# A change to a kernel

A Trainium2 kernel in raw Bass. Each change is traced through the code before it is run; then its result is given, and at the end why.

## The inputs

From the reference program:

~~~python
kernel_name = 'mk_xattn_ffn_d1_seqx_r4_3e3110'
~~~

The reference program's inputs, by name, type and shape:

~~~text
x: float32 [1, 2048, 256]
ctx_1024: float32 [1, 1601, 256]
L0_xattn_Wq: float32 [256, 256]
L0_xattn_bq: float32 [256]
L0_xattn_Wk: float32 [256, 256]
L0_xattn_bk: float32 [256]
L0_xattn_Wv: float32 [256, 256]
L0_xattn_bv: float32 [256]
L0_xattn_Wo: float32 [256, 256]
L0_xattn_bo: float32 [256]
L0_ffn_W_in: float32 [256, 1024]
L0_ffn_b_in: float32 [1024]
L0_ffn_W_out: float32 [1024, 256]
L0_ffn_b_out: float32 [256]
~~~

## The kernel

This version passes the check below. Parts that the changes do not touch are left out, as marked.

~~~python
import concourse.bass as bass
from concourse import mybir
from contextlib import ExitStack
import numpy as np
T = 2048
TC = 1601
D = 256
FF = 1024
NA, NB = 128, 16
NS, NG, NJ = 64, 16, 4
NM = 32
TOPK = int(2 * np.log(T))
AF = TC // NB
NC = 112
def shape_tables():
    a, b = np.arange(NA), np.arange(NB)
    F = np.zeros((NA, NS, 2))
    for s in range(NS):
        F[:, s, 0] = np.cos(2 * np.pi * ((s * a) % NA) / NA)
        F[:, s, 1] = -np.sin(2 * np.pi * ((s * a) % NA) / NA)
    F[:, 0, 1] = 1.0 - 2.0 * (a % 2)
    U = np.zeros((NS, NM, NB, 2))
    V = np.zeros((NS, NM, NB, 2))
    sign = np.ones((NS, NM))
    for s in range(NS):
        for m in range(NM):
            k, part = m // 2, m % 2
            if s:
                f, w = s + NA * k, 2
            elif k == 0:
                f, w, part, src = (T // 2) * part, 1, 0, 0
            elif k < 8:
                f, w, src = NA * k, 2, 0
            else:
                f, w, src = NA // 2 + NA * (k - 8), 2, 1
            th = 2 * np.pi * ((f * b) % T) / T
            c, n = np.cos(th), -np.sin(th)
            if s:
                U[s, m, :, 0], U[s, m, :, 1] = (c, -n) if part == 0 else (n, c)
            else:
                U[s, m, :, src] = c if part == 0 else n
            V[s, m] = U[s, m] * w / T
            if part:
                sign[s, m] = 1.0 if f > T // 2 else -1.0
    P = V * (sign / D)[:, :, None, None]
    UR, UI, W = np.zeros_like(U), np.zeros_like(U), np.zeros_like(V)
    for m in range(NM):
        UR[:, m], UI[:, m] = U[:, m - m % 2], U[:, m - m % 2 + 1]
        W[:, m] = -V[:, m + 1] if m % 2 == 0 else V[:, m - 1]
# ... lines 50 to 55 stand in the diff
        "F": F.reshape(NA, 128),
        "IB": np.tile(np.concatenate([ind[:, 1].ravel(), ind[:, 0].ravel(), ind[0, :, :].ravel()])[None], (128, 1)),
# ... lines 58 to 73 stand in the diff
        at[k] = (pos, pos + x.shape[1])
        pos += x.shape[1]
    return np.concatenate(list(out.values()), 1).astype(np.float32), at
def build(nc, x, ctx_in, wqT, wkT, wvT, wo, winT, wout, cols, rows, tab, out, at):
    f32, bf16, f16 = mybir.dt.float32, mybir.dt.bfloat16, mybir.dt.float16
    ALU, ACT, AX = mybir.AluOpType, mybir.ActivationFunctionType, mybir.AxisListType
    MAGIC = 12582912.0
    TAKEN = -3.3e38
    NCONST = tab.shape[1]
    es = ExitStack()
    with es:
# ... lines 85 to 90 left out
        xh = slot(2)
        xt = slot(3)
        BU = slot(4, 2048).rearrange("p (g c) -> p g c", g=NG)
        NM_ = slot(4, 2048, 2048).rearrange("p (g c) -> p g c", g=NG)
        BUT = slot(6, 2048).rearrange("p (g c) -> p g c", g=NG)
        MIX = slot(6, 2048, 2048).rearrange("p (g c) -> p g c", g=NG)
        ct = slot(5)
        steps = slot(4, 2048, 2048)
        yn = slot(6)
        qt = slot(7)
# ... lines 101 to 107 left out
        def sb(name, shape, dt=f32):
            return es.enter_context(nc.sbuf_tensor(name, shape, dt))
        tabs = sb("tabs", [128, NCONST])
        def tb(name, p=128):
            return tabs[0:p, at[name][0]:at[name][1]]
        def tb3(name):
            return tb(name).rearrange("p (g c) -> p g c", g=NG)
        wqT_s, wkT_s, wvT_s, wo_s = (slot(6, 512, 512 * i).rearrange("p (h n) -> p h n", h=2) for i in range(4))
        wqk, wvo = sb("wqk", [128, 2, D]), sb("wvo", [128, 2, D])
        dcr = sb("dcr", [128, 2, 32])
        qrow = sb("qrow", [1, 32])
        bvo = sb("bvo", [128, D])
        bvb = slot(6, 256, 2304).rearrange("p (h n) -> p h n", h=2)
        winq = sb("winq", [128, 2, FF], bf16)
        woutq = sb("woutq", [128, 8, D], f16)
        colv = sb("colv", [128, 16])
        rowv = sb("rowv", [128, D])
        scr = sb("scr", [128, 4, 1024])
        scr16 = scr[:].rearrange("p n c -> p (n c)").bitcast(mybir.dt.int16)\
                      .rearrange("p (n c two) -> p n c two", n=4, two=2)[:, :, :, 0]
        winq_t = wraw[:, 0:1024].bitcast(bf16).rearrange("p (f d) -> p f d", f=8)
        wtmp = scr[:, 3, 0:2 * D].rearrange("p (n c) -> p n c", n=2)
# ... lines 130 to 138 stand in the diff
            return sm[0:p, sq[0] - n:sq[0]]
        eps, one, posM, negM, mhalf, ve = *(small(1) for _ in range(5)), small(4)
        wqb = small(2)
        st = small(96).rearrange("p (b k) -> p b k", b=NB)
# ... lines 143 to 149 stand in the diff
        cand = scr[0:NB, 2, 0:256]
        left = scr[0:NB, 2, 256:256 + 128]
        left2 = scr[:, 2, 512:512 + 256]
        r1, r2 = small(16), small(16)
        wx, wm, wom = small(8), small(8), small(8)
        rf, hrf, wg, rwg = small(8), small(8), small(1), small(1)
        ss1, ss2 = small(8), small(8)
        ym, hm, am, yb, hb = small(4), small(17), small(1), small(1), small(1)
        ysc, hsc, sc1, sc2 = small(1), small(1), small(8), small(1)
        a1, a2, a3 = small(1, 1), small(1, 1), small(1, 1)
        ones = sb("ones", [128, 128])
        inv = sb("inv", [1, 128])
        identb = sb("identb", [128, 128], bf16)
        ps = es.enter_context(nc.psum_tensor("ps", [128, 8, 512], f32))
        def sem(name):
            return es.enter_context(nc.semaphore(name))
        names = ("ld_F ld_ib ld_wqk ld_tab ld_wv ld_win ld_wout ld_col ld_row "
                 "pe dve_link act_link pool_const bu_ready z_a z_d bt_zero x2b_ready nz_ready "
                 "xh_a xh_d steps_1 steps_ready dc_zero qt_ready wqk_ready wqb_ready dc_ready wvo_ready bvo_ready bvb_ready gram_a gram_d ab_ready own_ready "
                 "ss1_ready ss2_ready wt_ready woutq_ready mean_ready cand_ready v16_ready ex_ready eq_ready wn_ready "
                 "w1_ready vh_ready mix_ready bt_ready w2_ready nm_ready os_a os_d tr_a x2_ready sd_ready "
# ... lines 171 to 173 left out
        S = {n: sem(n) for n in names}
        ld_ctx = [sem(f"ld_ctx{i}") for i in range(4)]
        ld_half = [sem(f"ld_half{i}") for i in range(2)]
        ld_xs = [sem(f"ld_x{i}") for i in range(4)]
# ... lines 178 to 186 stand in the diff
            order += [("IV", i), ("TR", i + 2)]
        order += [("IV", 6), ("IV", 7), ("WB", 0), ("WB", 1)]
        for i in range(0, 8, 2):
            order += [("TY", i), ("TY", i + 1), ("HT", 1 + i // 2)]
        order += [("AM1", 0), ("AM2", 0), ("HT", 5)]
        order += [("M1", i) for i in range(8)] + [("WG1", 0)] + [("M1", i) for i in range(8, 16)] + [("WG2", 0)]
        order += [("M1", i) for i in range(16, 32)] + [("HT", 6), ("HM1", 0), ("HM2", 0), ("HT", 7)]
        order += [("M2", i) for i in range(8)]
        nth = {u: n for n, u in enumerate(order)}
        emptied = {
            "HT": lambda i: [],
            "CD": lambda i: [(S["ct_ready"], i + 1)],
            "GG": lambda i: [(S["wqk_ready"], 1)],
            "SM": lambda i: [(S["dc_ready"], 1)],
            "XD": lambda i: [(S["xt_a" if i % 2 == 0 else "xt_d"], i // 2 + 1)],
            "QP": lambda i: [(S["qt_ready"], i + 1)],
# ... lines 203 to 209 stand in the diff
            "MX": lambda i: [(S["mix_ready"], i + 1)],
            "WG1": lambda i: [(S["wg_ready"], 1)],
            "WG2": lambda i: [(S["rf_ready"], 1)],
            "WB": lambda i: [(S["winq_ready"], i + 1)],
            "TM": lambda i: [(S["cand_ready"], 1)],
            "BC": lambda i: [(S["v16_ready"], 1)],
            "EQ": lambda i: [(S["wn_ready"], 1)],
            "W1": lambda i: [(S["w1_ready"], 1)],
            "W2": lambda i: [(S["w2_ready"], 2)],
# ... lines 219 to 239 left out
        def bank(stage, i):
            return ps[:, nth[stage, i] % 8, :]
        def filled(eng, stage, i):
            eng.wait_ge(S["pe"], nth[stage, i] + 1)
        def take_bank(pe, stage, i):
            n = nth[stage, i]
            if n >= 8:
                prev, k = order[n - 8]
                for s, v in emptied[prev](k):
                    pe.wait_ge(s, v)
            return bank(stage, i)
        block = es.enter_context(nc.Block())
        @block.sync
        def _(sp):
            c3 = ctx_in.rearrange("(a b) d -> a (b d)", b=NB)
            sp.dma_start(tb("F"), tab[:, at["F"][0]:at["F"][1]]).then_inc(S["ld_F"], 16)
# ... lines 256 to 261 left out
            sp.dma_start(tb("IB"), tab[:, at["IB"][0]:at["IB"][1]]).then_inc(S["ld_ib"], 16)
# ... lines 263 to 265 left out
            sp.dma_start(wvT_s, wvT.rearrange("(h p) n -> p h n", p=128)).then_inc(S["ld_wv"], 16)
            sp.dma_start(wo_s, wo.rearrange("(h p) n -> p h n", p=128)).then_inc(S["ld_wv"], 16)
            sp.dma_start(tabs[:, at["UT"][0]:NCONST], tab[:, at["UT"][0]:NCONST]).then_inc(S["ld_tab"], 16)
            sp.dma_start(rowv[:], rows[0:1, :].to_broadcast([128, D])).then_inc(S["ld_row"], 16)
# ... lines 270 to 287 left out
        def _(pool):
# ... lines 289 to 294 left out
            g.memset(ones[:], 1.0).then_inc(S["ones_ready"], 1)
# ... lines 296 to 303 left out
            g.memset(qrow[:], 0.0).then_inc(S["dc_zero"], 1)
            g.memset(BU, 0.0).then_inc(S["pool_const"], 1)
            pool.wait_ge(S["ld_ib"], 16)
            s4 = steps.rearrange("p (s b r) -> p b s r", b=NB, r=2)
            g.tensor_copy(s4[:, 1:NB], tb("IB")[:, 0:128].rearrange("p (s r) -> p s r", r=2).unsqueeze(1).to_broadcast([128, NB - 1, NS, 2]))\
             .then_inc(S["steps_1"], 1)
            g.tensor_copy(s4[:, 0], tb("IB")[:, 128:256].rearrange("p (s r) -> p s r", r=2)).then_inc(S["steps_ready"], 1)
            pool.wait_ge(S["ld_tab"], 16)
            g.tensor_copy(identb[:], tb("I")).then_inc(S["identb_ready"], 1)
# ... lines 313 to 319 left out
            for k in range(3):
# ... lines 321 to 329 left out
                g.tensor_scalar(nmr[:, q], nmr[:, q], -1.0, None, ALU.mult).then_inc(S["rs2_ready"], 1)
                pool.wait_ge(S["rs2_ready"], k + 1)
                b = 4 * k + 3
                g.tensor_scalar(yn[:, 256 * b:256 * b + 256], xs[:, 256 * b:256 * b + 256], rs[:, b:b + 1], nmr[:, b:b + 1],
                                ALU.mult, ALU.add).then_inc(S["y_p"], 1)
            pool.wait_ge(S["ld_row"], 16)
            pool.wait_ge(S["yq_ready"], 4)
            g.tensor_tensor(x3, x3, rowv[:].unsqueeze(1).to_broadcast([128, NB, D]), ALU.add).then_inc(S["x2b_ready"], 1)
            pool.wait_ge(S["hsc_ready"], 1)
            for n in POOL_ROUNDS:
                pool.wait_ge(S["hq_ready"], n - 3)
                g.tensor_scalar(scr[:, n % 4, :], piece(H, n), hsc, MAGIC, ALU.mult, ALU.add).then_inc(S["hu_p"], 1)
# ... lines 342 to 349 left out
        def _(act):
            a = nc.scalar
            linked = [0]
            def link(ins_):
                linked[0] += 1
                ins_.then_inc(S["act_link"], 1)
                act.wait_ge(S["act_link"], linked[0])
# ... lines 357 to 359 left out
            for i in range(8):
                filled(act, "CD", i)
                a.copy(spread(ct, i % 2, i // 2), bank("CD", i).rearrange("p (b s r) -> p b s r", b=4, r=2)).then_inc(S["ct_ready"], 1)
            x3 = xs.rearrange("p (b d) -> p b d", b=NB)
            xh3 = xh.rearrange("p (b d) -> p b d", b=NB)
            y3 = yn.rearrange("p (b d) -> p b d", b=NB)
            filled(act, "GG", 0)
            a.copy(wqk[:].rearrange("p h n -> p (h n)"), bank("GG", 0)).then_inc(S["wqk_ready"], 1)
            filled(act, "SM", 0)
            sm_ = bank("SM", 0)
            a.copy(wqb, sm_[:, 0:2]).then_inc(S["wqb_ready"], 1)
            act.wait_ge(S["dc_zero"], 1)
            for k in range(2):
                a.mul(dcr[:, k, 0:32:2], sm_[:, 2 + k:3 + k].to_broadcast([128, NB]), float(NA))
            a.mul(qrow[0:1, 0:32:2], sm_[0:1, 4:5].to_broadcast([1, NB]), float(NA)).then_inc(S["dc_ready"], 1)
# ... lines 375 to 384 left out
            act.wait_ge(S["ld_tab"], 16)
            for j in range(NJ):
                q = slice(32 * j, 32 * j + 32)
                a.copy(BU[q, :, q], tb3("UT")[q]).then_inc(S["bu_ready"], 1)
            for i in range(0, 8, 2):
                filled(act, "XD", i)
                a.copy(spread(xt, 0, i // 2), bank("XD", i).rearrange("p (b s r) -> p b s r", b=4, r=2)).then_inc(S["xt_a"], 1)
            win3 = wraw[:, 0:2048].rearrange("p (f d) -> p f d", f=8)
            wou3 = wraw[:, 2048:4096].rearrange("p (f d) -> p f d", f=8)
            def quantise(w3, scales, to, f):
                for k in range(2):
                    ins_ = a.activation(wtmp[:, k], w3[:, f + k, :], ACT.Identity, bias=posM, scale=scales[:, f + k:f + k + 1])
                link(ins_)
                for k in range(2):
                    ins_ = a.activation(to[:, f + k, :], wtmp[:, k], ACT.Identity, bias=negM)
                link(ins_)
                return ins_
            filled(act, "WVO", 0)
            a.copy(wvo[:].rearrange("p h n -> p (h n)"), bank("WVO", 0)).then_inc(S["wvo_ready"], 1)
            filled(act, "BVO", 0)
            a.copy(bvo[:], bank("BVO", 0)[:, 0:D]).then_inc(S["bvo_ready"], 1)
            filled(act, "GR", 0)
            a.copy(gram[:, 0:8, :], bank("GR", 0)[:, 0:256].rearrange("p (g c) -> p g c", g=8)).then_inc(S["gram_a"], 1)
            act.wait_ge(S["ss1_ready"], 1)
            for f in range(0, 8, 2):
                quantise(win3, ss1, winq_t, f)
            a.copy(warm[:, 1:2], one).then_inc(S["wt_ready"], 1)
            act.wait_ge(S["bt_zero"], 1)
            for j in range(NJ):
# ... lines 414 to 425 stand in the diff
                for i in units:
                    filled(act, "MX", i)
                    a.copy(MIX[:, 4 * i:4 * i + 4, :].rearrange("p g c -> p (g c)"), bank("MX", i)).then_inc(S["mix_ready"], 1)
            def place(h):
                act.wait_ge(S["nm_c"], h + 1)
                gs = slice(8 * h, 8 * h + 8)
                for j in (0, 1):
                    q = slice(32 * j, 32 * j + 32)
                    ins_ = a.copy(NM_[q, gs, q], pr1[q, gs])
# ... lines 435 to 438 left out
            for i in range(0, 8, 2):
                if i == 4:
                    mixed(2, 3)
                filled(act, "OO", i)
                ins_ = a.copy(spectrum(0, i // 2), bank("OO", i).rearrange("p (s b r) -> p b s r", b=NB, r=2))
# ... lines 444 to 449 left out
            def transposed(k):
                for i in (2 * k, 2 * k + 1):
                    filled(act, "TY", i)
                    a.copy(qt.rearrange("p (h t) -> p h t", h=2)[:, :, 256 * i:256 * i + 256],
                           bank("TY", i).rearrange("p (h t) -> p h t", h=2)).then_inc(S["yt_ready"], 1)
# ... lines 455 to 459 left out
            def turned(i):
                filled(act, "TR", i)
                a.copy(ct[:, 512 * i:512 * i + 512], bank("TR", i)).then_inc(S["tr_a"], 1)
# ... lines 463 to 468 left out
            for i in range(2):
                filled(act, "WB", i)
                a.copy(winq[:, i, :], bank("WB", i).bitcast(bf16)).then_inc(S["winq_ready"], 1)
# ... lines 472 to 482 left out
            yt3 = qt.rearrange("p (h t) -> p h t", h=2)
# ... lines 484 to 489 left out
            for n in range(32):
                c, f = n // 8, n % 8
                filled(act, "M1", n)
                a.activation(H[:, f, 512 * c:512 * c + 512], bank("M1", n), ACT.Gelu,
                             bias=colv[:, 6 + f:7 + f], scale=sc1[:, f:f + 1]).then_inc(S["h_ready"], 1)
            act.wait_ge(S["hsc_ready"], 1)
            def rounded(n):
                if n >= 4:
                    act.wait_ge(S["hq_ready"], n - 3)
                a.activation(scr[:, n % 4, :], piece(H, n),
# ... lines 500 to 511 left out
        def _(dve):
            v = nc.vector
            linked = [0]
            def link(ins_):
                linked[0] += 1
                ins_.then_inc(S["dve_link"], 1)
# ... lines 518 to 536 stand in the diff
                for b in range(8 * k + 6, 8 * k + 8):
                    ins_ = v.tensor_scalar(xh3[:, b, :], x3[:, b, :], mv[:, b, 0:1], rs[:, b:b + 1], ALU.subtract, ALU.mult)
                ins_.then_inc(S["xh_d"], 1)
            dve.wait_ge(S["ld_col"], 16)
            v.tensor_copy(bvb, colv[:, 4:6].unsqueeze(2).to_broadcast([128, 2, 128])).then_inc(S["bvb_ready"], 1)
# ... lines 542 to 550 left out
            def projected(i):
                h, c = i // 4, i % 4
                filled(dve, "QP", i)
                v.scalar_tensor_tensor(out=qt[:, h * 2048 + c * 512:h * 2048 + c * 512 + 512], in0=steps[:, 512 * c:512 * c + 512],
                                       scalar=wqb[:, h:h + 1], in1=bank("QP", i), op0=ALU.mult, op1=ALU.add).then_inc(S["qt_ready"], 1)
# ... lines 556 to 574 left out
            link(v.tensor_reduce(wx, win3, AX.X, ALU.max, apply_absolute_value=True))
            link(v.tensor_scalar(wx, wx, 1e-8, None, ALU.max))
            link(v.reciprocal(ss1, wx))
            v.tensor_scalar(ss1, ss1, 127.0, None, ALU.mult).then_inc(S["ss1_ready"], 1)
            for k in range(1, 8, 2):
# ... lines 580 to 590 stand in the diff
            link(v.tensor_scalar(wom, wom, 1e-8, None, ALU.max))
# ... lines 592 to 607 stand in the diff
            tm = bank("TM", 0)[0:NB, 0:128]
            link(v.max(m16[:, 0:8], tm))
            link(v.match_replace(left, m16[:, 0:8], tm, TAKEN))
# ... lines 611 to 617 stand in the diff
            link(v.match_replace(left2, v16[:, 0:8], bc, TAKEN))
            v.max(v16[:, 8:16], left2).then_inc(S["v16_ready"], 1)
            dve.wait_ge(S["v16_ready"], 1)
            last_v = v16[:, TOPK - 1:TOPK]
            link(v.tensor_scalar(eq, mean, last_v, None, ALU.is_equal))
# ... lines 623 to 639 stand in the diff
                gs = slice(8 * h, 8 * h + 8)
                v.tensor_tensor(pr1[:, gs], w2[:, gs], tb3("UR")[:, gs], ALU.mult)
                v.tensor_tensor(pr2[:, gs], w2[:, gs], tb3("UI")[:, gs], ALU.mult).then_inc(S["w2_ready"], 1)
                dve.wait_ge(S["w2_ready"], h + 1)
                v.tensor_reduce(r1[:, gs], pr1[:, gs], AX.X, ALU.add)
                link(v.tensor_reduce(r2[:, gs], pr2[:, gs], AX.X, ALU.add))
                v.tensor_tensor(pr1[:, gs], tb3("V")[:, gs], r1[:, gs].unsqueeze(2).to_broadcast([128, 8, 32]), ALU.mult)
                link(v.tensor_tensor(pr2[:, gs], tb3("W")[:, gs], r2[:, gs].unsqueeze(2).to_broadcast([128, 8, 32]), ALU.mult))
                v.tensor_tensor(pr1[:, gs], pr1[:, gs], pr2[:, gs], ALU.add).then_inc(S["nm_c"], 1)
                dve.wait_ge(S["nm_c"], h + 1)
                for j in (2, 3):
# ... lines 651 to 659 stand in the diff
                if i == 1:
                    ins_.then_inc(S["z_d"], 1)
                    dve.wait_ge(S["z_d"], 1)
                    ins_ = v.tensor_scalar(constant_bin(1), constant_bin(1), colv[:, 15:16], None, ALU.add)
                ins_.then_inc(S["os_d"], 1)
            y3 = yn.rearrange("p (b d) -> p b d", b=NB)
            def statistics(k):
                for i in (2 * k, 2 * k + 1):
                    filled(dve, "IV", i)
                    v.tensor_tensor(xs[:, 512 * i:512 * i + 512], bank("IV", i), xs[:, 512 * i:512 * i + 512], ALU.add)\
# ... lines 670 to 682 left out
            def normalise(k):
                for b in range(4 * k + ACT_SHARE[k], 4 * k + 4):
                    ins_ = v.tensor_scalar(y3[:, b, :], x3[:, b, :], mv[:, b, 0:1], rs[:, b:b + 1], ALU.subtract, ALU.mult)
                ins_.then_inc(S["y_d"], 1)
            def largest(k):
# ... lines 688 to 692 left out
                return v.tensor_reduce(ym[:, k:k + 1], y3[:, 4 * k:4 * k + 4, :].rearrange("p b d -> p (b d)"), AX.X,
# ... lines 694 to 704 left out
            v.reduce_max(am, ym, AX.X).then_inc(S["am_ready"], 1)
            filled(dve, "AM1", 0)
            v.reduce_max(a2, bank("AM1", 0)[0:1, 0:128], AX.X).then_inc(S["a1_ready"], 1)
            filled(dve, "AM2", 0)
            link(v.tensor_scalar(yb, bank("AM2", 0)[:, 0:1], 1e-8 / 32767.0, None, ALU.max))
# ... lines 710 to 713 left out
            def y_round(c):
                v.tensor_scalar(scr[:, c, :].rearrange("p (h t) -> p h t", h=2), yt3[:, :, 512 * c:512 * c + 512],
                                ysc, MAGIC, ALU.mult, ALU.add).then_inc(S["yu_ready"], 1)
# ... lines 717 to 724 left out
            v.tensor_scalar(sc1, wx, yb, None, ALU.mult).then_inc(S["ysc_ready"], 1)
# ... lines 726 to 729 left out
            for n in range(16):
                c, f = n // 4, 2 * (n % 4)
                if n == 4:
                    filled(dve, "WG1", 0)
                    v.reduce_max(a1, bank("WG1", 0)[0:1, 0:128], AX.X).then_inc(S["wg_ready"], 1)
                if n == 8:
# ... lines 736 to 738 left out
                    v.tensor_scalar(rf, wom, rwg, None, ALU.mult).then_inc(S["rf_ready"], 1)
# ... lines 740 to 744 left out
            v.reduce_max(am, hm, AX.X).then_inc(S["hm_ready"], 1)
            filled(dve, "HM1", 0)
            v.reduce_max(a3, bank("HM1", 0)[0:1, 0:128], AX.X).then_inc(S["ha_ready"], 1)
# ... lines 748 to 750 left out
            v.tensor_scalar(hrf, rf, hsc, None, ALU.mult).then_inc(S["hsc_ready"], 1)
            def rounded(n):
                if n >= 4:
                    dve.wait_ge(S["hq_ready"], n - 3)
                v.tensor_scalar(scr[:, n % 4, :], piece(H, n), hsc, MAGIC, ALU.mult, ALU.add).then_inc(S["hu_d"], 1)
            def low(n):
# ... lines 757 to 760 left out
                v.scalar_tensor_tensor(out=part, in0=scr16[:, n % 4, :], scalar=rf[:, f:f + 1], in1=piece(Hhi, n),
                                       op0=ALU.mult, op1=ALU.subtract).then_inc(S["hq_ready"], 1)
# ... lines 763 to 780 left out
        def _(pe):
            t = nc.tensor
            F = tb("F")
            def done(ins_):
                ins_.then_inc(S["pe"], 1)
            def keep_clock(i, n):
                o = take_bank(pe, "HT", i)
                for _ in range(n):
                    last = t.matmul(o[:, 0:256], ones[:].bitcast(bf16)[:, 0:128], ones[:].bitcast(bf16), start=True, stop=True)
                done(last)
# ... lines 791 to 793 left out
            for i in range(8):
# ... lines 795 to 797 left out
                o = take_bank(pe, "CD", i)
                for k in range(4):
# ... lines 800 to 802 left out
                    last = t.matmul(o[:, 128 * k:128 * k + 128], cx[0:NC, 256 * b + 128 * h:256 * b + 128 * h + 128],
                                    F[0:NC, :], start=True, stop=True)
                done(last)
            pe.wait_ge(S["ld_wqk"], 32)
            o = take_bank(pe, "GG", 0)
            for h in range(2):
                for k in range(2):
                    last = t.matmul(o[:, 256 * h:256 * h + 256], wkT_s[:, k, 128 * h:128 * h + 128], wqT_s[:, k, :],
                                    start=(k == 0), stop=(k == 1))
            done(last)
            pe.wait_ge(S["ld_col"], 16)
            o = take_bank(pe, "SM", 0)
# ... lines 815 to 818 left out
            for h in range(2):
                for k in range(2):
                    t.matmul(o[:, 2 + h:3 + h], wkT_s[:, k, 128 * h:128 * h + 128], colv[:, 2 + k:3 + k],
                             start=(k == 0), stop=(k == 1))
# ... lines 823 to 836 stand in the diff
                h, c = i // 4, i % 4
                o = take_bank(pe, "QP", i)
                for k in range(2):
                    last = t.matmul(o, wqk[:, k, 128 * h:128 * h + 128], ct[:, 2048 * k + 512 * c:2048 * k + 512 * c + 512],
                                    start=(k == 0), stop=(k == 1))
                done(last)
            for i in range(8):
# ... lines 844 to 848 left out
                o = take_bank(pe, "XD", i)
                for k in range(4):
                    b = 4 * bq + k
                    last = t.matmul(o[:, 128 * k:128 * k + 128], xh[:, 256 * b + 128 * h:256 * b + 128 * h + 128],
                                    F, start=True, stop=True)
# ... lines 854 to 931 stand in the diff
                    pe.wait_ge(S["nm_a"], i // 2 + 1)
                    o = take_bank(pe, "MX", i)
                    for m in range(4):
                        g = 4 * i + m
                        last = t.matmul(o[:, 128 * m:128 * m + 128], BUT[:, g, :], NM_[:, g, :], start=True, stop=True)
                    done(last)
# ... lines 938 to 944 stand in the diff
                        g = 4 * q + m
                        last = t.matmul(o[:, 128 * m:128 * m + 128], xh[:, 256 * g + 128 * h:256 * g + 128 * h + 128], MIX[:, g, :],
                                        start=True, stop=True)
                    done(last)
            def turn(i):
                o = take_bank(pe, "TR", i)
                for m in range(2):
                    for h in range(2):
                        c0 = 2048 * h + 128 * (2 * i + m)
                        last = t.transpose(o[:, 256 * m + 128 * h:256 * m + 128 * h + 128], cx[:, c0:c0 + 128], tb("I"))
                done(last)
            def inverse(i):
                pe.wait_ge(S["tr_a"], i + 1)
                done(t.matmul(take_bank(pe, "IV", i), tb("FT"), ct[:, 512 * i:512 * i + 512], start=True, stop=True))
# ... lines 959 to 966 stand in the diff
            pe.wait_ge(S["os_a"], 4)
            pe.wait_ge(S["os_d"], 4)
            turn(0)
            turn(1)
# ... lines 971 to 977 left out
            for h in range(2):
                o = take_bank(pe, "WB", h).bitcast(bf16)
                for f in range(8):
                    last = t.transpose(o[:, 128 * f:128 * f + 128], winq_t[:, f, 128 * h:128 * h + 128], identb[:])
                done(last)
            for i in range(8):
# ... lines 984 to 988 left out
                o = take_bank(pe, "TY", i)
                for h in range(2):
                    for m in range(2):
                        b = 2 * i + m
                        last = t.transpose(o[:, 256 * h + 128 * m:256 * h + 128 * m + 128],
                                           yn[:, 256 * b + 128 * h:256 * b + 128 * h + 128], tb("I"))
                done(last)
# ... lines 996 to 998 left out
            o = take_bank(pe, "AM1", 0)
            done(t.transpose(o[0:1, 0:128], am, tb("I")))
            pe.wait_ge(S["a1_ready"], 1)
            o = take_bank(pe, "AM2", 0)
            done(t.matmul(o[:, 0:1], inv[:], a2, start=True, stop=True))
            keep_clock(5, 8)
            pe.wait_ge(S["winq_ready"], 2)
            def hidden_units(n, count, c, f):
                o = [take_bank(pe, "M1", n + k) for k in range(count)]
                for h in range(2):
                    pe.wait_ge(S["yhi_ready"], h + 1 if c == 0 else c + 2)
                    for k in range(count):
                        fs = slice(128 * (f + k), 128 * (f + k) + 128)
                        t.matmul(o[k], winq[:, h, fs], yhi[:, h, 512 * c:512 * c + 512], start=(h == 0), stop=False)
                pe.wait_ge(S["yq_ready"], c + 1)
                for k in range(count):
                    for h in range(2):
                        fs = slice(128 * (f + k), 128 * (f + k) + 128)
                        last = t.matmul(o[k], winq[:, h, fs], ylo[:, h, 512 * c:512 * c + 512], start=False, stop=(h == 1))
# ... lines 1018 to 1042 left out
            for c in range(2):
# ... lines 1044 to 1064 left out
                for k in range(8):
                    product(o, k, Hhi[:, 7], c, 7)
                    last = product(o, k, Hlo8[:, 3], c, 7, stop=(k % 2 == 1))
# ... lines 1068 to 1075 left out
    tab, at = shape_tables()
# ... lines 1077 to 1093 left out
~~~

## The check

Each version is built for the chip and then run in the instruction-level simulator with its race detector on. The run must end, and the outputs must be finite and agree with the reference within bounds. A version can fail by a data race, a semaphore race, a deadlock, NaN or inf, wrong values, a read of memory that it has not written, or a refusal by the build. The simulator fills memory that was never written with NaN and refuses most reads of bytes that still belong to an earlier tile. The race detector takes semaphore waits and drains, with what follows from them, as order. Queue order serves between TensorE's matmuls and transposes, except in the row-tile case below; on another engine it does not order a compute instruction's write after an earlier compute instruction's read, whatever the distance. It also counts as data races, when nothing orders them, two engines on one PSUM bank and 32-partition quadrant, reads included; two matmuls from different row tiles of one tiling mode into one bank and quadrant; and two Pool instructions in which different Q7 cores both read or both write the same 16 partitions, the cores being counted from each operand's start partition. A wait on an engine's compute instruction covers its earlier compute instructions. Most reads of SBUF or PSUM bytes last written under another tensor's name are refused, padding included.

## Change 1, to the kernel above

~~~diff
--- before.py
+++ after.py
@@ -50,6 +50,10 @@
     UR[0, 1], UI[0, 0:2], W[0, 0:2] = U[0, 1], 0, 0
     rows = [AF + 1 if x < TC - AF * NB else AF for x in range(NB)]
     ind = np.stack([F[0:rows[x]].sum(0) for x in range(NB)], 1)
+    def quartered(x):
+        y = np.zeros((4, 32) + x.shape[1:])
+        y[:, 0:NG] = x.reshape((4, 4, NJ) + x.shape[1:]).swapaxes(1, 2).reshape((4, NG) + x.shape[1:])
+        return y.reshape((128,) + x.shape[1:])
     def by_row(x):
         return x.reshape(NG, NJ, NM, 32).transpose(1, 2, 0, 3).reshape(128, -1)
     out = {
@@ -58,16 +62,16 @@
         "UT": U.reshape(NG, NJ, NM, 32).transpose(1, 3, 0, 2).reshape(128, -1),
         "IND": ind.reshape(NG, 128).T,
         "U": by_row(U), "P": by_row(P),
-        "FR": np.concatenate([F.reshape(NA, NG, NJ, 2).transpose(2, 1, 3, 0).reshape(NS, 256), np.zeros((64, 256))], 0),
-        "J": np.kron(np.eye(NJ), np.ones((NM, NG))),
-        "JT": np.concatenate([np.kron(np.eye(NJ), np.ones((NG, NM))), np.zeros((64, 128))], 0),
-        "G": np.concatenate([np.tile(np.eye(NG), (NJ, 1)), np.zeros((64, NG))], 0),
+        "FR": quartered(F.transpose(1, 2, 0).reshape(NS, 256)),
+        "J": np.concatenate([np.kron(np.eye(NJ), np.ones((NM, 4))), np.zeros((128, NG))], 1),
+        "JT": quartered(np.einsum("gn,jm->gjnm", np.kron(np.eye(4), np.ones((4, 1))), np.kron(np.eye(NJ), np.ones((1, NM)))).reshape(NS, 512)),
+        "G": quartered(np.kron(np.tile(np.eye(4), (4, 1)), np.ones((NJ, 1)))),
         "UR": by_row(UR), "UI": by_row(UI), "V": by_row(V), "W": by_row(W),
         "FT": F.transpose(1, 2, 0).reshape(128, NA),
         "I": np.eye(128),
         "L": np.triu(np.ones((128, 128)), 1),
         "DK": np.concatenate([np.kron(np.eye(NB), np.ones((1, NB))), np.zeros((112, 256))], 0),
-        "FS": F.reshape(NA, NG, NJ, 2).transpose(0, 3, 2, 1).reshape(NA, 128),
+        "FS": quartered(F.transpose(1, 2, 0)).transpose(2, 1, 0).reshape(NA, 256),
     }
     at, pos = {}, 0
     for k, x in out.items():
@@ -130,9 +134,9 @@
         gram = scr[:, 0, 0:512].rearrange("p (g c) -> p g c", g=NG)
         pr1 = scr[:, 0, 512:1024].rearrange("p (g c) -> p g c", g=NG)
         pr2 = scr[:, 1, 0:512].rearrange("p (g c) -> p g c", g=NG)
-        own = scr[0:NS, 1, 512:1024]
-        ins = sb("ins", [NS, NM])
-        sm = sb("sm", [128, 705])
+        own = scr[:, 1, 512:512 + 128]
+        ins = sb("ins", [128, NM])
+        sm = sb("sm", [128, 721])
         sq = [0]
         def small(n, p=128):
             sq[0] += n
@@ -143,7 +147,7 @@
         mv = small(32).rearrange("p (b k) -> p b k", b=NB)
         sd, rs, nt, nmr = small(16), small(16), small(16), small(16)
         warm = small(2)
-        ab, mean, ex, wn, eq, pre, gone = (small(16) for _ in range(7))
+        ab, mean, ex, wn, eq, pre, gone, above = (small(16) for _ in range(8))
         negmx, zr, rz, eqrow, neq = (small(1) for _ in range(5))
         m16 = small(16, NB)
         v16, exv, eqv = small(16), small(16), small(16)
@@ -178,9 +182,10 @@
         order = []
         order += [("HT", 0)] + [("CD", i) for i in range(8)] + [("GG", 0), ("SM", 0)]
         order += [("QP", i) for i in range(8)] + [("XD", i) for i in range(8)]
-        order += [("WVO", 0), ("BVO", 0), ("GR", 0), ("GR", 1), ("VP", 0), ("UU", 0), ("VP", 1), ("IN", 0)]
-        order += [("ME", 0), ("TM", 0), ("VP", 2), ("BC", 0), ("VP", 3), ("EQ", 0), ("W1", 0), ("W2", 0)]
-        order += [("VP", 4), ("VP", 5), ("MX", 0), ("MX", 1), ("VP", 6), ("VP", 7)]
+        order += [("WVO", 0), ("BVO", 0), ("VP", 0), ("GR", 0), ("VP", 1), ("VP", 2), ("GR", 1), ("UU", 0), ("VP", 3), ("UU", 1)]
+        order += [("VP", 4), ("IN", 0), ("VP", 5), ("ME", 0), ("TM", 0), ("VP", 6), ("VP", 7), ("BC", 0), ("VP", 8), ("VP", 9)]
+        order += [("EQ", 0), ("VP", 10), ("W1", 0), ("W2", 0)] + [("VP", i) for i in range(11, 15)]
+        order += [("MX", 0), ("MX", 1), ("VP", 15)]
         order += [("OO", i) for i in range(4)] + [("MX", 2), ("MX", 3)]
         order += [("OO", i) for i in range(4, 8)] + [("TR", 0), ("TR", 1)]
         for i in range(6):
@@ -203,7 +208,7 @@
             "GR": lambda i: [(S["gram_d" if i else "gram_a"], 1)],
             "WVO": lambda i: [(S["wvo_ready"], 1)],
             "BVO": lambda i: [(S["bvo_ready"], 1)],
-            "UU": lambda i: [(S["ab_ready"], 1)],
+            "UU": lambda i: [(S["ab_ready"], i + 1)],
             "VP": lambda i: [(S["vh_ready"], i + 1)],
             "IN": lambda i: [(S["own_ready"], 1)],
             "ME": lambda i: [(S["mean_ready"], 1)],
@@ -414,12 +419,14 @@
                 q = slice(32 * j, 32 * j + 32)
                 a.copy(BUT[q, :, q], tb3("U")[q]).then_inc(S["bt_ready"], 1)
             a.activation(warm[:, 0:1], one, ACT.Exp)
+            act.wait_ge(S["ss2_ready"], 1)
+            for f in range(0, 4, 2):
+                quantise(wou3, ss2, woutq, f)
             act.wait_ge(S["v16_ready"], 1)
             link(a.mul(negmx, v16[:, 0:1], -1.0))
             a.activation(exv[:, 0:TOPK], v16[:, 0:TOPK], ACT.Exp, bias=negmx, accum_out=zr)
             a.activation(ex, mean, ACT.Exp, bias=negmx).then_inc(S["ex_ready"], 1)
-            act.wait_ge(S["ss2_ready"], 1)
-            for f in range(0, 8, 2):
+            for f in range(4, 8, 2):
                 quantise(wou3, ss2, woutq, f)
             a.copy(warm[:, 1:2], one).then_inc(S["woutq_ready"], 1)
             def mixed(*units):
@@ -518,19 +525,15 @@
                 dve.wait_ge(S["dve_link"], linked[0])
             x3 = xs.rearrange("p (b d) -> p b d", b=NB)
             xh3 = xh.rearrange("p (b d) -> p b d", b=NB)
-            def vproj(i):
-                filled(dve, "VP", i)
-                for k in range(2):
-                    gg = 2 * i + k
-                    ins_ = v.scalar_tensor_tensor(out=xh[:, 256 * gg:256 * gg + 256], in0=bvo[:],
-                                                  scalar=tb("IND")[:, gg:gg + 1],
-                                                  in1=bank("VP", i)[:, 256 * k:256 * k + 256],
-                                                  op0=ALU.mult, op1=ALU.add)
-                ins_.then_inc(S["vh_ready"], 1)
+            def vproj(*units):
+                for i in units:
+                    filled(dve, "VP", i)
+                    v.scalar_tensor_tensor(out=xh[:, 256 * i:256 * i + 256], in0=bvo[:], scalar=tb("IND")[:, i:i + 1],
+                                           in1=bank("VP", i)[:, 0:256], op0=ALU.mult, op1=ALU.add).then_inc(S["vh_ready"], 1)
             def spread_bins(dst, src):
-                return v.tensor_tensor(dst.rearrange("s (g b r) -> s g b r", g=NG, r=2),
-                                       src[0:NS, 0:NM].rearrange("s (r b) -> s b r", r=2).unsqueeze(1).to_broadcast([NS, NG, NB, 2]),
-                                       tb("G", NS).unsqueeze(2).unsqueeze(3).to_broadcast([NS, NG, NB, 2]), ALU.mult)
+                return v.tensor_tensor(dst.rearrange("s (g b r) -> s g b r", g=4, r=2),
+                                       src[:, 0:NM].rearrange("s (r b) -> s b r", r=2).unsqueeze(1).to_broadcast([128, 4, NB, 2]),
+                                       tb("G").unsqueeze(2).unsqueeze(3).to_broadcast([128, 4, NB, 2]), ALU.mult)
             def normalise_x(k):
                 dve.wait_ge(S["sd_ready"], k + 1)
                 reciprocal_root(v, 8 * k, 8 * k + 8, link, v.reciprocal(rs[:, 8 * k:8 * k + 8], sd[:, 8 * k:8 * k + 8])).then_inc(S["rs_ready"], 1)
@@ -580,11 +583,6 @@
                 filled(dve, "XD", k)
                 v.tensor_copy(spread(xt, 1, k // 2), bank("XD", k).rearrange("p (b s r) -> p b s r", b=4, r=2))\
                  .then_inc(S["xt_d"], 1)
-            dve.wait_ge(S["ld_tab"], 16)
-            dve.wait_ge(S["bvo_ready"], 1)
-            filled(dve, "GR", 1)
-            v.tensor_copy(gram[:, 8:16, :], bank("GR", 1)[:, 0:256].rearrange("p (g c) -> p g c", g=8)).then_inc(S["gram_d"], 1)
-            vproj(0)
             dve.wait_ge(S["ld_wout"], 16)
             wou3 = wraw[:, 2048:4096].rearrange("p (f d) -> p f d", f=8)
             link(v.tensor_reduce(wom, wou3, AX.X, ALU.max, apply_absolute_value=True))
@@ -592,16 +590,24 @@
             v.tensor_reduce(wg, wom, AX.X, ALU.max).then_inc(S["wom_ready"], 1)
             link(v.reciprocal(ss2, wom))
             v.tensor_scalar(ss2, ss2, 127.0, None, ALU.mult).then_inc(S["ss2_ready"], 1)
-            filled(dve, "UU", 0)
-            link(v.tensor_tensor(pr1, bank("UU", 0).rearrange("p (g c) -> p g c", g=NG), tb3("U"), ALU.mult))
-            link(v.tensor_reduce(ab, pr1, AX.X, ALU.add))
-            v.tensor_tensor(pr2, tb3("P"), ab.unsqueeze(2).to_broadcast([128, NG, 32]), ALU.mult)\
-             .then_inc(S["ab_ready"], 1)
-            vproj(1)
+            dve.wait_ge(S["ld_tab"], 16)
+            dve.wait_ge(S["bvo_ready"], 1)
+            vproj(0, 1, 2)
+            filled(dve, "GR", 1)
+            v.tensor_copy(gram[:, 8:16, :], bank("GR", 1)[:, 0:256].rearrange("p (g c) -> p g c", g=8)).then_inc(S["gram_d"], 1)
+            for h in range(2):
+                gs = slice(8 * h, 8 * h + 8)
+                filled(dve, "UU", h)
+                link(v.tensor_tensor(pr1[:, gs], bank("UU", h)[:, 0:256].rearrange("p (g c) -> p g c", g=8), tb3("U")[:, gs], ALU.mult))
+                link(v.tensor_reduce(ab[:, gs], pr1[:, gs], AX.X, ALU.add))
+                v.tensor_tensor(pr2[:, gs], tb3("P")[:, gs], ab[:, gs].unsqueeze(2).to_broadcast([128, 8, 32]), ALU.mult)\
+                 .then_inc(S["ab_ready"], 1)
+                vproj(3 + h)
             filled(dve, "IN", 0)
-            link(v.tensor_tensor(own.rearrange("s (g c) -> s g c", g=NG), bank("IN", 0)[0:NS, :].rearrange("s (g c) -> s g c", g=NG),
-                                 tb("G", NS).unsqueeze(2).to_broadcast([NS, NG, NM]), ALU.mult))
-            v.tensor_reduce(ins[:], own.rearrange("s (g c) -> s c g", g=NG), AX.X, ALU.add).then_inc(S["own_ready"], 1)
+            link(v.tensor_tensor(own.rearrange("s (g c) -> s g c", g=4), bank("IN", 0)[:, 0:128].rearrange("s (g c) -> s g c", g=4),
+                                 tb("G").unsqueeze(2).to_broadcast([128, 4, NM]), ALU.mult))
+            v.tensor_reduce(ins[:], own.rearrange("s (g c) -> s c g", g=4), AX.X, ALU.add).then_inc(S["own_ready"], 1)
+            vproj(5)
             filled(dve, "ME", 0)
             v.tensor_copy(mean, bank("ME", 0)[:, 0:NB]).then_inc(S["mean_ready"], 1)
             filled(dve, "TM", 0)
@@ -611,7 +617,7 @@
             link(v.max(m16[:, 8:16], left))
             v.tensor_tensor(cand.rearrange("p (k i) -> p k i", k=NB), m16.unsqueeze(1).to_broadcast([NB, NB, NB]),
                             tb("DK", NB).rearrange("p (k i) -> p k i", k=NB), ALU.mult).then_inc(S["cand_ready"], 1)
-            vproj(2)
+            vproj(6, 7)
             filled(dve, "BC", 0)
             bc = bank("BC", 0)[:, 0:256]
             link(v.max(v16[:, 0:8], bc))
@@ -623,17 +629,19 @@
             v.reduce_sum(eqrow, eq, AX.X).then_inc(S["eq_ready"], 1)
             link(v.tensor_scalar(eqv[:, 0:TOPK], v16[:, 0:TOPK], last_v, None, ALU.is_equal))
             link(v.reduce_sum(neq, eqv[:, 0:TOPK], AX.X))
+            link(v.tensor_scalar(above, mean, last_v, None, ALU.is_gt))
             dve.wait_ge(S["ex_ready"], 1)
             link(v.reciprocal(rz, zr))
+            link(v.tensor_scalar(ex, ex, rz, None, ALU.mult))
             filled(dve, "EQ", 0)
             link(v.tensor_tensor_scan(pre, ones[:, 0:NB], eq, bank("EQ", 0)[:, 0:1], ALU.mult, ALU.add))
             link(v.scalar_tensor_tensor(out=gone, in0=pre, scalar=neq, in1=eq, op0=ALU.is_le, op1=ALU.mult))
-            link(v.scalar_tensor_tensor(out=gone, in0=mean, scalar=last_v, in1=gone, op0=ALU.is_gt, op1=ALU.add))
-            v.scalar_tensor_tensor(out=wn, in0=gone, scalar=rz, in1=ex, op0=ALU.mult, op1=ALU.mult)\
-             .then_inc(S["wn_ready"], 1)
+            link(v.tensor_tensor(gone, gone, above, ALU.add))
+            v.tensor_tensor(wn, gone, ex, ALU.mult).then_inc(S["wn_ready"], 1)
+            vproj(8)
             filled(dve, "W1", 0)
             spread_bins(own, bank("W1", 0)).then_inc(S["w1_ready"], 1)
-            vproj(3)
+            vproj(9, 10)
             filled(dve, "W2", 0)
             w2 = bank("W2", 0).rearrange("p (g c) -> p g c", g=NG)
             for h in range(2):
@@ -651,9 +659,8 @@
                     q = slice(32 * j, 32 * j + 32)
                     ins_ = v.tensor_copy(NM_[q, gs, q], pr1[q, gs])
                 ins_.then_inc(S["nm_ready"], 1)
-                vproj(4 + h)
-            vproj(6)
-            vproj(7)
+                vproj(11 + 2 * h, 12 + 2 * h)
+            vproj(15)
             for i in range(1, 8, 2):
                 filled(dve, "OO", i)
                 ins_ = v.tensor_copy(spectrum(1, i // 2), bank("OO", i).rearrange("p (s b r) -> p b s r", b=NB, r=2))
@@ -823,14 +830,14 @@
             for k in range(2):
                 last = t.matmul(o[0:1, 4:5], colv[:, k:k + 1], colv[:, 2 + k:3 + k], start=(k == 0), stop=(k == 1))
             done(last)
-            def vproj(i):
-                o = take_bank(pe, "VP", i)
-                for m in range(2):
-                    for k in range(2):
-                        c0 = 2048 * k + 128 * (2 * i + m)
-                        last = t.matmul(o[:, 256 * m:256 * m + 256], ct[:, c0:c0 + 128], wvo[:, k, :],
-                                        start=(k == 0), stop=(k == 1))
-                done(last)
+            def value_product(o, i, k):
+                c0 = 2048 * k + 128 * i
+                return t.matmul(o[:, 0:256], ct[:, c0:c0 + 128], wvo[:, k, :], start=(k == 0), stop=(k == 1))
+            def vproj(*units):
+                for i in units:
+                    o = take_bank(pe, "VP", i)
+                    value_product(o, i, 0)
+                    done(value_product(o, i, 1))
             pe.wait_ge(S["wqk_ready"], 1)
             pe.wait_ge(S["ct_ready"], 8)
             for i in range(8):
@@ -854,78 +861,112 @@
                 done(last)
             def quadrants():
                 return [(j, slice(32 * j, 32 * j + 32)) for j in range(NJ)]
-            def gramian(i):
-                o = take_bank(pe, "GR", i)
-                for m in range(8):
-                    for k in range(2):
-                        for j, q in quadrants():
-                            c0 = 2048 * k + 128 * (8 * i + m) + 32 * j
-                            last = t.matmul(o[q, 32 * m:32 * m + 32], qt[:, c0:c0 + 32], xt[:, c0:c0 + 32],
-                                            start=(k == 0), stop=(k == 1))
-                            if c0 == 0:
-                                t.matmul(o[q, 0:32], ct[:, 0:32], dcr[:, 0, :], start=False, stop=False)
-                                t.matmul(o[q, 0:32], ct[:, 2048:2080], dcr[:, 1, :], start=False, stop=False)
-                                t.matmul(o[q, 0:32], tb("IB", 1)[:, 256:288], qrow[:], start=False, stop=False)
-                done(last)
+            def gramian(o, g):
+                m = g % 8
+                for k in range(2):
+                    for j, q in quadrants():
+                        c0 = 2048 * k + 128 * g + 32 * j
+                        last = t.matmul(o[q, 32 * m:32 * m + 32], qt[:, c0:c0 + 32], xt[:, c0:c0 + 32],
+                                        start=(k == 0), stop=(k == 1))
+                        if c0 == 0:
+                            t.matmul(o[q, 0:32], ct[:, 0:32], dcr[:, 0, :], start=False, stop=False)
+                            t.matmul(o[q, 0:32], ct[:, 2048:2080], dcr[:, 1, :], start=False, stop=False)
+                            t.matmul(o[q, 0:32], tb("IB", 1)[:, 256:288], qrow[:], start=False, stop=False)
+                return last
+            def weight_product(o, h, k):
+                return t.matmul(o[:, 256 * h:256 * h + 256], wvT_s[:, k, 128 * h:128 * h + 128], wo_s[:, k, :],
+                                start=(k == 0), stop=(k == 1))
+            def both_ways(o, g):
+                return t.matmul(o[:, 32 * (g % 8):32 * (g % 8) + 32], BU[:, g, :], gram[:, g, :], start=True, stop=True)
             pe.wait_ge(S["ld_wv"], 32)
-            o = take_bank(pe, "WVO", 0)
-            for h in range(2):
-                for k in range(2):
-                    last = t.matmul(o[:, 256 * h:256 * h + 256], wvT_s[:, k, 128 * h:128 * h + 128], wo_s[:, k, :],
-                                    start=(k == 0), stop=(k == 1))
-            done(last)
-            pe.wait_ge(S["bvb_ready"], 1)
-            o = take_bank(pe, "BVO", 0)
-            for k in range(2):
-                last = t.matmul(o[:, 0:D], bvb[:, k, :], wo_s[:, k, :], start=(k == 0), stop=(k == 1))
-            done(last)
+            ow = take_bank(pe, "WVO", 0)
+            weight_product(ow, 0, 0)
+            weight_product(ow, 0, 1)
             pe.wait_ge(S["qt_ready"], 8)
             pe.wait_ge(S["xt_a"], 4)
             pe.wait_ge(S["xt_d"], 4)
             pe.wait_ge(S["dc_ready"], 1)
-            gramian(0)
-            gramian(1)
+            og = take_bank(pe, "GR", 0)
+            gramian(og, 0)
+            weight_product(ow, 1, 0)
+            gramian(og, 1)
+            done(weight_product(ow, 1, 1))
+            gramian(og, 2)
+            pe.wait_ge(S["bvb_ready"], 1)
+            ob = take_bank(pe, "BVO", 0)
+            t.matmul(ob[:, 0:D], bvb[:, 0, :], wo_s[:, 0, :], start=True, stop=False)
+            gramian(og, 3)
+            done(t.matmul(ob[:, 0:D], bvb[:, 1, :], wo_s[:, 1, :], start=False, stop=True))
+            gramian(og, 4)
             pe.wait_ge(S["wvo_ready"], 1)
-            vproj(0)
+            o = take_bank(pe, "VP", 0)
+            value_product(o, 0, 0)
+            gramian(og, 5)
+            done(value_product(o, 0, 1))
+            gramian(og, 6)
+            o = take_bank(pe, "VP", 1)
+            value_product(o, 1, 0)
+            done(gramian(og, 7))
+            done(value_product(o, 1, 1))
+            og = take_bank(pe, "GR", 1)
+            gramian(og, 8)
+            o = take_bank(pe, "VP", 2)
+            value_product(o, 2, 0)
+            gramian(og, 9)
+            done(value_product(o, 2, 1))
+            gramian(og, 10)
             pe.wait_ge(S["bu_ready"], NJ)
-            o = take_bank(pe, "UU", 0)
             pe.wait_ge(S["gram_a"], 1)
-            for g in range(NG):
-                if g == 8:
-                    pe.wait_ge(S["gram_d"], 1)
-                last = t.matmul(o[:, 32 * g:32 * g + 32], BU[:, g, :], gram[:, g, :], start=True, stop=True)
+            ou = take_bank(pe, "UU", 0)
+            for g in range(11, 16):
+                both_ways(ou, g - 11)
+                last = gramian(og, g)
             done(last)
-            vproj(1)
-            pe.wait_ge(S["ab_ready"], 1)
+            for g in range(5, 8):
+                last = both_ways(ou, g)
+            done(last)
+            vproj(3)
+            pe.wait_ge(S["gram_d"], 1)
+            ou = take_bank(pe, "UU", 1)
+            for g in range(8, 16):
+                last = both_ways(ou, g)
+            done(last)
+            vproj(4)
+            pe.wait_ge(S["ab_ready"], 2)
             o = take_bank(pe, "IN", 0)
-            done(t.matmul(o[0:NS, :], tb("J"), pr2.rearrange("p g c -> p (g c)"), start=True, stop=True))
+            for n, q in quadrants():
+                last = t.matmul(o[q, 0:128], tb("J"), pr2[:, 4 * n:4 * n + 4, :].rearrange("p g c -> p (g c)"), start=True, stop=True)
+            done(last)
+            vproj(5)
             pe.wait_ge(S["own_ready"], 1)
             o = take_bank(pe, "ME", 0)
             for r in range(2):
-                last = t.matmul(o[:, 0:NB], tb("FR", NS)[:, 128 * r:128 * r + 128], ins[:, r:NM:2],
+                last = t.matmul(o[:, 0:NB], tb("FR")[:, 128 * r:128 * r + 128], ins[:, r:NM:2],
                                 start=(r == 0), stop=(r == 1))
             done(last)
             pe.wait_ge(S["mean_ready"], 1)
             o = take_bank(pe, "TM", 0)
             done(t.transpose(o[0:NB, 0:128], mean, tb("I")))
-            vproj(2)
+            vproj(6, 7)
             pe.wait_ge(S["cand_ready"], 1)
             o = take_bank(pe, "BC", 0)
             done(t.matmul(o[:, 0:256], ones[0:NB, :], cand, start=True, stop=True))
-            vproj(3)
+            vproj(8, 9)
             pe.wait_ge(S["eq_ready"], 1)
             o = take_bank(pe, "EQ", 0)
             done(t.matmul(o[:, 0:1], tb("L"), eqrow, start=True, stop=True))
+            vproj(10)
             pe.wait_ge(S["wn_ready"], 1)
             o = take_bank(pe, "W1", 0)
             for r in range(2):
-                last = t.matmul(o[0:NS, 16 * r:16 * r + 16], tb("FS")[:, NS * r:NS * r + NS], wn, start=True, stop=True)
+                last = t.matmul(o[:, 16 * r:16 * r + 16], tb("FS")[:, 128 * r:128 * r + 128], wn, start=True, stop=True)
             done(last)
             pe.wait_ge(S["w1_ready"], 1)
             o = take_bank(pe, "W2", 0)
-            done(t.matmul(o, tb("JT", NS), own, start=True, stop=True))
-            vproj(4)
-            vproj(5)
+            for n in range(4):
+                last = t.matmul(o[:, 128 * n:128 * n + 128], tb("JT")[:, 128 * n:128 * n + 128], own, start=True, stop=True)
+            done(last)
+            vproj(11, 12, 13, 14)
             def mix(*units):
                 for i in units:
                     pe.wait_ge(S["nm_ready"], i // 2 + 1)
@@ -938,7 +979,7 @@
             def attend(*units):
                 for i in units:
                     q, h = i // 2, i % 2
-                    pe.wait_ge(S["vh_ready"], 2 * q + 2)
+                    pe.wait_ge(S["vh_ready"], 4 * q + 4)
                     pe.wait_ge(S["mix_ready"], q + 1)
                     o = take_bank(pe, "OO", i)
                     for m in range(4):
@@ -959,8 +1000,7 @@
             pe.wait_ge(S["nz_ready"], 1)
             pe.wait_ge(S["bt_ready"], NJ)
             mix(0, 1)
-            vproj(6)
-            vproj(7)
+            vproj(15)
             attend(0, 1, 2, 3)
             mix(2, 3)
             attend(4, 5, 6, 7)
~~~

### Trace

1. The diff, hunk by hunk.
- Tables: new `quartered`; FR, J, JT, G, FS are re-laid for 128 rows in four blocks of 32.
- `own` becomes [128,128], `ins` [128,32], `sm` 721 columns, new `above`.
- `order`: 16 VP units, 2 UU units, new sequence; `emptied["UU"]` becomes `i + 1`.
- ACT: half of the `wou3` quantise moves ahead of `v16_ready`.
- DVE: `vproj` per 256 columns; `spread_bins` with g=4; the GR1 block moves behind the `wom` block; UU in halves; IN on 128 columns; `wn` refactored.
- PE: WVO, BVO, GR, VP and UU interleaved; IN and W2 become four matmuls; `attend` waits `4 * q + 4`.

2. Does `order` match PE's `done` sequence? HT0 is 0, CD 1-8, GG 9, SM 10, QP 11-18, XD 19-26. Then, as index(bank): WVO 27(3), BVO 28(4), VP0 29(5), GR0 30(6), VP1 31(7), VP2 32(0), GR1 33(1), UU0 34(2), VP3 35(3), UU1 36(4), VP4 37(5), IN 38(6), VP5 39(7), ME 40(0), TM 41(1), VP6 42(2), VP7 43(3), BC 44(4), VP8 45(5), VP9 46(6), EQ 47(7), VP10 48(0), W1 49(1), W2 50(2), VP11-14 51-54(3-6), MX0 55(7), MX1 56(0), VP15 57(1), OO0 58(2). PE increments after `weight_product(ow, 1, 1)`, the second BVO matmul, `value_product(o, 0, 1)`, `gramian(og, 7)`, VP1, VP2, gramian 15, both_ways 7, VP3, UU1, VP4, IN, VP5, ME, TM, VP6, VP7, BC, VP8, VP9, EQ, VP10, W1, W2, VP11-14, MX0, MX1, VP15. The two lists are identical, so every `filled` value names its own unit.

3. Can the interleaved open units collide or lose partial sums? Open together are WVO(3)+GR0(6), BVO(4)+GR0, VP0(5)+GR0, VP1(7)+GR0, VP2(0)+GR1(1), UU0(2)+GR1. The Trainium skill, "PSUM — Partial Sum Buffer", states that a starting matmul clears bits only in its own bank and quadrants. Within GR each g finishes k=0 and k=1 before g+1 starts. WVO finishes h=0 before h=1 starts. IN, W2 and UU matmuls are each start and stop. All operands start at partition 0, so no second row tile appears. Banks 3-7, 0, 1, 2 are first freed by XD0-7, and PE already waits `xt_a` 4 and `xt_d` 4 before GR0.

4. Bank reuse, unit n against n-8. VP3 waits wvo_ready, UU1 bvo_ready, VP4 vh 1, IN gram_a, VP5 vh 2, ME vh 3, TM gram_d, VP6 ab 1, VP7 vh 4, BC ab 2, VP8 vh 5, VP9 own, EQ vh 6, VP10 mean, W1 cand, W2 vh 7, VP11 vh 8, VP12 v16, VP13 vh 9, VP14 vh 10, MX0 wn, MX1 vh 11, VP15 w1, OO0 w2 2, OO1-3 vh 12-14, MX2 vh 15, OO5 vh 16. `ab_ready` rides on the `pr2` product, which follows the linked read of the UU bank; each count comes from one engine in order.

5. Deadlock? DVE runs vp0-2, GR1, UU0, vp3, UU1, vp4, IN, vp5, ME, TM, vp6-7, BC, EQ, vp8, W1, vp9-10, W2 h0, vp11-12, h1, vp13-14, vp15. PE's mid-stream waits `wvo_ready` and `gram_a` come after the `done` that ACT needs. EQ needs eq_ready and vh 6, both given before `filled(dve, "EQ", 0)`. VP10 needs only mean. W1 needs wn and cand. W2 needs w1 and vh 7. VP13 and VP14 need vh 9 and 10, given before W2 is read. MX0 and MX1 need `nm_ready` 1; VP15 follows them and DVE asks for it last. ACT's `ss2_ready` now comes earlier on DVE, before any GR or VP wait. No cycle forms among printed lines. The DMA behind `ld_wout` and the producer of `bt_zero` are left out.

6. Waits of the removed DVE block: `ld_tab`, `bvo_ready` and `filled GR 1` reappear before `vproj(0, 1, 2)` and the gram copy. The `wom` block in between reads only `wou3` under `ld_wout`. PE's reads of J, FR, JT, FS follow `ab_ready` 2, hence `ld_tab`.

7. `xh` as value buffer. `vproj` writes columns 256i for i=0..15 after `filled VP i`, later than all XD matmuls that read `xh`. `attend` q=0 reads g 0-3 under vh 4, q=3 reads g 12-15 under vh 16; the new count fits.

8. UU coverage. `both_ways(ou, g - 11)` gives g 0-4, the next loop 5-7, under `gram_a` and `bu_ready`; UU1 gives 8-15 under `gram_d`. Columns 0:256 are fully written and only those are read. The halves of `pr1`, `ab`, `pr2` are disjoint, and IN waits `ab_ready` 2.

9. Table algebra, with s = 4g + j and `pr2` rows (j,m). IN quadrant n takes g = 4n+gl. J column 4j+i sums over m of block j, so row 32n+4j+i holds columns (gl,c); columns 16-31 of J are zero, so M=32 writes the whole quadrant. `quartered` reshapes s as (n,i,j) and swaps to (n,j,i): row 32n+4j+i is s = 16n+4i+j, that is g = 4n+i. G row s has its one at column g mod 4 = i, which selects gl = i. Example s=22: g=5, j=2, row 32+8+1=41, column 1. FR is [row,(r,a)] and FS is [a,(r,row)] with the same map. JT[s,(n,j',m)] is one for g//4=n and j=j', so W2 column 128n+32gl+c at row (j,m) receives `own` of s=4(4n+gl)+j, the earlier layout. Padding rows are written zeros, never unwritten memory.

10. `own` and `ins`. `own` is written on all 128 partitions, linked, reduced under `own_ready`; `spread_bins` rewrites it after `filled W1`, which follows PE's `own_ready` wait. W1 writes `o[:, 0:32]` on 128 partitions, exactly what is read. Each DVE operation has at most one PSUM input.

11. `wn`. `above` reads `mean` (ordered through TM) and `last_v` (after `v16_ready`), and is linked. `ex *= rz` follows `ex_ready` and the linked reciprocal. `gone + above` times `ex*rz` equals the old expression up to rounding. `sm` grows by 16 for one more `small(16)`: 705+16=721.

12. Moved quantise. `wtmp` was last read in a linked activation of the `win3` pass, `ss2_ready` is waited first, and f=0,2 plus f=4,6 cover all eight rows before `woutq_ready`. `scr[:, 3]` is disjoint from `gram`, `pr1`, `pr2`, `own`, `cand`.

13. Space. `tabs` changes by -32+384-12+128 = 468 floats, 1872 bytes, plus 64 for `sm`. The slot allocation is left out, so the total cannot be formed.

14. Weighing. No printed line yields a fault: counts match, banks are guarded, and the tables agree. The riskiest new access is the early `take_bank(pe, "GR", 0)` and the VP writes beside ACT and DVE reads of neighbouring banks, closed by `emptied[prev](k)` and the matching `done` order. Remaining doubt lies in the unseen producer of `bt_zero` and the SBUF total. The version is expected to pass.

Verdict before the run: it passes the check (chance of passing: 85 in 100).

### Result

The version passed the check. It also gave the right result on a Trainium2 chip.

## Why change 1 passed

A near version failed with a data race:

~~~text
PsumBankConflict: PSUM bank conflict (core 0): PE WRITE(ps) and the earlier PE WRITE(ps) both use PSUM bank 2, partitions 0-31, and nothing orders them: the earlier instruction is PE instruction #299 and engine PE is only synchronized with PE instructions through #298. PSUM collision: two Tensor Engine matmuls from different row tiles (stationary operands at SBUF partitions 0 and 32, tiling mode 32x128) write the same PSUM bank quadrant (partitions 0-127 and 0-127) without ordering. The PE array runs different row tiles of one tiling mode concurrently; on trn2 this is NRT error 1004 (PSUM_COLLISION) at 4 or more fp32 columns per matmul and silently wrong sums at 1-2 columns.
[cut]
~~~

From that version to this one:

~~~diff
--- before.py
+++ after.py
@@ -65,5 +65,5 @@
         "FR": quartered(F.transpose(1, 2, 0).reshape(NS, 256)),
         "J": np.concatenate([np.kron(np.eye(NJ), np.ones((NM, 4))), np.zeros((128, NG))], 1),
-        "JT": quartered(np.kron(np.ones((NG, 1)), np.kron(np.eye(NJ), np.ones((1, NM))))),
+        "JT": quartered(np.einsum("gn,jm->gjnm", np.kron(np.eye(4), np.ones((4, 1))), np.kron(np.eye(NJ), np.ones((1, NM)))).reshape(NS, 512)),
         "G": quartered(np.kron(np.tile(np.eye(4), (4, 1)), np.ones((NJ, 1)))),
         "UR": by_row(UR), "UI": by_row(UI), "V": by_row(V), "W": by_row(W),
@@ -964,6 +964,6 @@
             pe.wait_ge(S["w1_ready"], 1)
             o = take_bank(pe, "W2", 0)
-            for n, q in quadrants():
-                last = t.matmul(o[:, 128 * n:128 * n + 128], tb("JT")[q, :], own[q, :], start=True, stop=True)
+            for n in range(4):
+                last = t.matmul(o[:, 128 * n:128 * n + 128], tb("JT")[:, 128 * n:128 * n + 128], own, start=True, stop=True)
             done(last)
             vproj(11, 12, 13, 14)
~~~

The riskiest place was the W2 stage, where four matmuls write `o[:, 128 * n:128 * n + 128]` into one bank, unit 50, bank 2, with only queue order between them.

In the near version the operands were `tb("JT")[q, :]` and `own[q, :]`. Each matmul contracted over 32 partitions starting at 0, 32, 64 or 96, a different row tile each time, and wrote all 128 partitions. The message names bank 2, stationary operands at partitions 0 and 32, and mode 32x128. The pair is likely n=0 (#299) and n=1.

The rule is in the message and in the Trainium skill, "PSUM — Partial Sum Buffer", and the two agree. Different column tiles may share a bank, but different row tiles of one tiling mode may not write one bank and quadrant unordered. Here disjoint columns did not help. The near version on a chip: not run.

The passing line uses `tb("JT")[:, 128 * n:128 * n + 128]` and the whole `own`, so all four matmuls start at partition 0 and queue order suffices. The choice of block moves into the table: the 512-column JT is zero unless g // 4 equals n. IN and `gramian` still loop over `quadrants()`, but they slice only the output, `o[q, ...]`, which makes column tiles.

The trace in hindsight. Step 3 decided it: "All operands start at partition 0, so no second row tile appears" holds for the matmul inputs and closes the fault the near version hit. Step 9 supplied the JT selection that makes the full-depth form correct. Step 14 named the early GR0 bank and the VP writes as riskiest and did not single out W2. Step 5 left open the `ld_wout` DMA and the producer of `bt_zero`, and step 13 the SBUF total; all three rest on left-out lines. The pass settles them: the 1872 plus 64 added bytes fit and no wait cycle forms.

To carry over. When one matmul is split into several that write the same PSUM bank, check the start partition of each one's inputs. Slicing the output by quadrant is allowed, but slicing the inputs by quadrant makes different row tiles, which in one tiling mode queue order does not separate on one bank and quadrant.
